# A change to a kernel

A Trainium2 kernel in Tile. Each change is traced through the code before it is run; then its result is given, and at the end why.

## The inputs

From the reference program:

~~~python
kernel_name = 'mk_hybrid_d2_jaxref_r8_0173d2'
~~~

The reference program's inputs, by name, type and shape:

~~~text
L0_attn_a_u: float32 [8, 512, 128]
L0_attn_a_a_params: float32 [64]
L0_attn_a_B_w: float32 [128, 128]
L0_attn_a_C_w: float32 [128, 128]
L0_attn_a_D: float32 [128]
L0_attn_b_Wq: float32 [4, 128, 128]
L0_attn_b_bq: float32 [4, 128]
L0_attn_b_Wk: float32 [4, 128, 128]
L0_attn_b_bk: float32 [4, 128]
L0_attn_b_Wv: float32 [4, 128, 128]
L0_attn_b_bv: float32 [4, 128]
L0_attn_b_Wo: float32 [4, 128, 128]
L0_attn_b_bo: float32 [4, 128]
L0_attn_b_W1: float32 [4, 128, 512]
L0_attn_b_b1: float32 [4, 512]
L0_attn_b_W2: float32 [4, 512, 128]
L0_attn_b_b2: float32 [4, 128]
L0_attn_b_ln1_s: float32 [4, 128]
L0_attn_b_ln1_b: float32 [4, 128]
L0_attn_b_ln2_s: float32 [4, 128]
L0_attn_b_ln2_b: float32 [4, 128]
L0_attn_b_lnf_s: float32 [128]
L0_attn_b_lnf_b: float32 [128]
L0_ffn_W1: float32 [512, 128]
L0_ffn_b1: float32 [512]
L0_ffn_W2: float32 [128, 512]
L0_ffn_b2: float32 [128]
L0_ffn_scale: float32 []
L1_attn_a_ln1_g: float32 [128]
L1_attn_a_ln1_b: float32 [128]
L1_attn_a_Wqkv: float32 [128, 384]
L1_attn_a_bqkv: float32 [384]
L1_attn_a_Wo: float32 [128, 128]
L1_attn_a_bo: float32 [128]
L1_attn_a_ln2_g: float32 [128]
L1_attn_a_ln2_b: float32 [128]
L1_attn_a_W1: float32 [128, 512]
L1_attn_a_b1: float32 [512]
L1_attn_a_W2: float32 [512, 128]
L1_attn_a_b2: float32 [128]
L1_attn_b_up_w: float32 [256, 128]
L1_attn_b_gate_w: float32 [256, 128]
L1_attn_b_conv_w: float32 [256, 4]
L1_attn_b_conv_b: float32 [256]
L1_attn_b_q_w: float32 [64, 256]
L1_attn_b_k_w: float32 [64, 256]
L1_attn_b_g_w: float32 [64, 256]
L1_attn_b_g_b: float32 [64]
L1_attn_b_tau_w: float32 [64, 256]
L1_attn_b_tau_b: float32 [64]
L1_attn_b_ig_w1: float32 [16, 256]
L1_attn_b_ig_w2: float32 [256, 16]
L1_attn_b_ig_b2: float32 [256]
L1_attn_b_residual_weight: float32 [256]
L1_attn_b_norm_weight: float32 [256]
L1_attn_b_down_w: float32 [128, 256]
L1_ffn_norm_scale: float32 [128]
L1_ffn_w_router: float32 [8, 128]
L1_ffn_w_up: float32 [8, 704, 128]
L1_ffn_w_down: float32 [8, 128, 352]
~~~

## The kernel

This version passes the check below. Parts that the changes do not touch are left out, as marked.

~~~python
import math
from contextlib import ExitStack
import numpy as np
import concourse.bass as bass
import concourse.tile as tile
from concourse import mybir
from concourse._compat import with_exitstack
F32 = mybir.dt.float32
I32 = mybir.dt.int32
AF = mybir.ActivationFunctionType
ALU = mybir.AluOpType
AX = mybir.AxisListType
PSUM = bass.MemoryType.PSUM
P = 128
B = 8
S = 512
D = 128
NT = S // P
PHASES = ("rotate", "lora", "encoder", "lora", "causal", "moe", "gated", "moe")
def braid(steps, width=2, lag=4):
    steps, live = iter(steps), []
    more = True
    while more or live:
        if more and len(live) < width and (not live or live[-1][1] >= lag):
            new = next(steps, None)
            more = new is not None
            if more:
                live.append([new, 0])
        for one in list(live):
            one[1] += 1
            if next(one[0], one) is one:
                live.remove(one)
class Net:
    def __init__(self, ctx, tc, drams, offsets):
        self.tc, self.nc = tc, tc.nc
        self.drams, self.offsets = drams, offsets
        self.const = ctx.enter_context(tc.tile_pool(name="const", bufs=1))
        self.small = ctx.enter_context(tc.tile_pool(name="small", bufs=4))
        self.work = ctx.enter_context(tc.tile_pool(name="work", bufs=2))
        self.psum = ctx.enter_context(tc.tile_pool(name="psum", bufs=2, space=PSUM))
        self.turn = 0
        self.x = self.const.tile([P, B * NT, D], F32, name="x")
        self.packs = {}
    def ps(self, shape, tag="a"):
        return self.psum.tile(shape, F32, tag=tag, name=f"ps_{tag}", bufs={"a": 4, "b": 2, "c": 2}[tag])
    def load(self, name, pool=None, queue=None, parts=1, rows=None):
        dram = self.drams[name]
        n = dram.shape[1]
        if rows:
            dram = dram.to_broadcast([rows, n])
        t = (pool or self.const).tile([dram.shape[0], n], dram.dtype, name=f"w_{name}")
        step = -(-n // parts)
        for at in range(0, n, step):
            (queue or self.nc.sync).dma_start(t[:, at : at + step], dram[:, at : at + step])
        fields = {}
        for key, (at, shape) in self.offsets[name].items():
            v = t[:, at : at + math.prod(shape)]
            if len(shape) == 2:
                v = v.rearrange("p (a b) -> p a b", b=shape[1])
            elif len(shape) == 3:
                v = v.rearrange("p (a b c) -> p a b c", b=shape[1], c=shape[2])
            fields[key] = v
        self.packs[name] = fields
        return fields
    def evac(self, out, in_):
        self.turn += 1
        if self.turn % 2:
            self.nc.scalar.copy(out, in_)
        else:
            self.nc.vector.tensor_copy(out, in_)
    def rsqrt(self, out, in_, n, eps, scale=1.0):
        nc = self.nc
        v = self.small.tile([P, n], F32, name="rs_v")
        nc.vector.tensor_scalar(v, in_, scale, eps, ALU.mult, ALU.add)
        nc.gpsimd.tensor_tensor(out, v, self.mhalf[:, :n], ALU.pow)
    def norm(self, src, dst, n=NT):
        nc = self.nc
        st = self.small.tile([P, n, 6], F32, name="ln_st")
        mv = self.small.tile([P, n, 2], F32, name="ln_mv")
        rs = self.small.tile([P, n], F32, name="ln_rs")
# ... lines 81 to 84 left out
        for t in range(n):
            nc.vector.tensor_scalar(
                dst[:, t, :], src[:, t, :], mv[:, t, 0:1], rs[:, t : t + 1], ALU.subtract, ALU.mult
            )
    def flip(self, src, dst, scale=None, bias=None, tag="b"):
        nc = self.nc
        pt = self.ps([P, NT, P], tag)
        for t in range(NT):
            nc.tensor.transpose(pt[:, t, :], src[:, t, :], self.ident)
        flat = pt.rearrange("p t d -> p (t d)")
        if scale is None:
            self.evac(dst, flat)
        elif bias is None:
            nc.scalar.activation(dst, flat, AF.Copy, scale=scale)
        else:
            nc.scalar.activation(dst, flat, AF.Identity, scale=scale, bias=bias)
    def xb(self, b):
        return self.x[:, b * NT : (b + 1) * NT, :]
    def zin(self, b):
        z = self.work.tile([P, NT, D], F32, name="z")
        self.norm(self.xb(b), z)
        return z
    def add_bias(self, x, bias):
        self.nc.gpsimd.tensor_tensor(x, x, bias[:, None, :].to_broadcast([P, NT, D]), ALU.add)
    def add_x(self, b, what):
        self.nc.vector.tensor_tensor(self.xb(b), self.xb(b), what, ALU.add)
def rotate_block(k):
# ... lines 112 to 114 left out
    with tc.tile_pool(name="rot", bufs=1) as pool, tc.tile_pool(name="rot_t", bufs=2) as tmp:
        h = pool.tile([P, B, S], F32, name="h")
        zt = pool.tile([P, B, S], F32, name="zt_all")
# ... lines 118 to 123 left out
        cs = pool.tile([P, lv], F32, name="cs")
        sn = pool.tile([P, lv], F32, name="sn")
        t = pool.tile([P, 6], F32, name="eig")
# ... lines 127 to 135 left out
        sq = pool.tile([P, 2 * lv], F32, name="eig_sq")
# ... lines 137 to 144 left out
        ra = pool.tile([P, lv, P], F32, name="ra")
        rb = pool.tile([P, lv, P], F32, name="rb")
        wt = pool.tile([P, lv, P], F32, name="wt")
        for i in range(lv):
            c0, s0 = cs[:, i : i + 1], sn[:, i : i + 1]
            u = tmp.tile([P, P], F32, name="u")
            v = tmp.tile([P, P], F32, name="v")
# ... lines 152 to 155 left out
        for at in range(0, lv, 4):
# ... lines 157 to 160 left out
            nc.vector.tensor_scalar(wt[:, at : at + n, :], pw, 1.0 / P, None, ALU.mult)
        def level(i, first, count):
            d = 1 << i
            seqs = min(max(1, S // count), B // 2)
            for b in range(0, B, seqs):
                to = h[:, b : b + seqs, first : first + (count - 1) * 2 * d + 1 : 2 * d]
                of = h[:, b : b + seqs, first - d : first - d + (count - 1) * 2 * d + 1 : 2 * d]
                ph = k.ps([P, seqs, count])
                nc.tensor.matmul(ph, wt[:, i, :], of, start=True, stop=True)
                nc.vector.tensor_tensor(to, to, ph, ALU.add)
# ... lines 171 to 174 left out
        dg = pool.tile([P, P], F32, name="dg")
        nc.vector.tensor_scalar(dg, k.ident, k.col["D"], None, ALU.mult)
# ... lines 177 to 183 left out
def lora_block(k):
    nc, tc = k.nc, k.tc
    w = k.packs["f"]
    with tc.tile_pool(name="lora", bufs=2) as pool:
        def steps(b):
# ... lines 189 to 191 left out
            zt = k.work.tile([P, S], F32, name="zt")
# ... lines 193 to 196 left out
            left = pool.tile([4, 2, D], F32, name="left")
            nc.vector.tensor_scalar(left, pt[:, 0:2, :], k.col["scale"][0:4, :], None, ALU.mult)
            e1 = pool.tile([4, 4, D], F32, name="e1")
            e2 = pool.tile([4, 4, 4, 32], F32, name="e2")
# ... lines 201 to 211 left out
            w1 = pool.tile([P, 512], F32, name="w1e")
            w2 = pool.tile([P, 4, D], F32, name="w2e")
# ... lines 214 to 229 left out
        braid((steps(b) for b in range(B)), lag=2)
def mlp_up(k, pool, ht, w1, b1, func):
    nc = k.nc
    g = pool.tile([P, 4, S], F32, name="mlp_g")
    for c in range(4):
        ph = k.ps([P, S])
        nc.tensor.matmul(ph, w1[:, c * P : (c + 1) * P], ht, start=True, stop=True)
        nc.scalar.activation(g[:, c, :], ph, func, bias=b1[:, c : c + 1])
    return g
def mlp_down(k, g, w2):
    nc = k.nc
    py = k.ps([P, NT, D], "c")
    for t in range(NT):
        for c in range(4):
            nc.tensor.matmul(
                py[:, t, :], g[:, c, t * P : (t + 1) * P], w2[:, c, :], start=(c == 0), stop=(c == 3)
            )
    return py
def project(k, at, w, bias=None, tag="c"):
    nc = k.nc
    py = k.ps([P, NT, D], tag)
    for t in range(NT):
        nc.tensor.matmul(py[:, t, :], at[:, t * P : (t + 1) * P], w, start=True, stop=bias is None)
        if bias is not None:
            nc.tensor.matmul(py[:, t, :], k.ones, bias[0:1], start=False, stop=True)
    return py
def encoder_block(k):
    nc, tc = k.nc, k.tc
    w = k.packs["e"]
    col, row = k.col, k.row
    H, DK, L = 16, 8, 4
    with tc.tile_pool(name="enc1", bufs=1) as one, tc.tile_pool(name="enc", bufs=2) as pool:
        xe = one.tile([P, B * NT, D], F32, name="xe")
        bq1 = one.tile([P, L], F32, name="bq1")
# ... lines 264 to 269 left out
        def steps(l, b):
# ... lines 271 to 274 left out
            hn = k.work.tile([P, NT, D], F32, name="hn")
# ... lines 276 to 278 left out
            ht = k.work.tile([P, S], F32, name="zt")
# ... lines 280 to 283 left out
            qm = pool.tile([P, S], F32, name="qm")
            nc.vector.tensor_scalar(qm, pq, col["e_bq"][:, l : l + 1], 0.0, ALU.add, ALU.min)
            nc.scalar.activation(qm, qm, AF.Exp)
            qp = pool.tile([P, S], F32, name="qp")
            nc.vector.scalar_tensor_tensor(qp, pq, bq1[:, l : l + 1], qm, ALU.add, ALU.max)
            kp = pool.tile([P, NT, D], F32, name="kp")
            vx = pool.tile([P, NT, D + 1], F32, name="vx")
            nc.gpsimd.memset(vx[:, :, D : D + 1], 1.0)
            for u in range(2):
# ... lines 293 to 297 left out
                km = pool.tile([P, 2, D], F32, name="km")
# ... lines 299 to 308 left out
            kv = pool.tile([P, D + H], F32, name="kv")
            nc.vector.tensor_tensor(kv[:, 0:D], pkv[:, 0:D], w["block8"], ALU.mult)
            ks = k.small.tile([P, 1], F32, name="ks")
# ... lines 312 to 314 left out
            at = pool.tile([P, NT, D], F32, name="at")
            for u in range(2):
# ... lines 317 to 320 left out
                den = k.small.tile([P, 2, H], F32, name="den")
# ... lines 322 to 331 left out
            att = pool.tile([P, S], F32, name="att")
# ... lines 333 to 336 left out
            hn = k.work.tile([P, NT, D], F32, name="hn")
# ... lines 338 to 340 left out
            ht = k.work.tile([P, S], F32, name="zt")
# ... lines 342 to 346 left out
        braid((steps(l, b) for l in range(L) for b in range(B)), lag=5)
        sc, bi = k.lnf[:, 0:1, :], k.lnf[:, 1:2, :]
        for b in range(B):
            y = k.work.tile([P, NT, D], F32, name="z")
# ... lines 351 to 354 left out
def causal_block(k):
    nc, tc = k.nc, k.tc
    w = k.packs["l"]
    col, row = k.col, k.row
    H, DK = 16, 8
    with tc.tile_pool(name="cau", bufs=2) as pool, tc.tile_pool(name="cau4", bufs=4) as ahead:
        for b in range(B):
            z = k.zin(b)
            hn = k.work.tile([P, NT, D], F32, name="hn")
            k.norm(z, hn)
            ht = k.work.tile([P, S], F32, name="zt")
            k.flip(hn, ht, col["l_ln1s"], col["l_ln1b"])
            rot = []
            for i, (cos, sin) in enumerate((("cosq", "sinq"), ("cosk", "sink"))):
# ... lines 369 to 371 left out
                ra = pool.tile([P, S], F32, name="ra")
                rb = pool.tile([P, S], F32, name="rb")
# ... lines 374 to 376 left out
                r = pool.tile([P, S], F32, name=f"rot{i}")
# ... lines 378 to 380 left out
            qm = pool.tile([P, 4, S], F32, name="qm4")
# ... lines 382 to 384 left out
            v = pool.tile([P, NT, D], F32, name="vtok")
            k.evac(v, pv)
            o = pool.tile([P, NT, D], F32, name="o")
            dens, pos = {}, {}
            def scores(t, h):
                nk = (t + 1) * P
                if h == 0:
                    dens[t] = k.small.tile([P, H], F32, name="sden")
# ... lines 393 to 398 left out
                sm = ahead.tile([P, S], F32, name="sm")
                least = k.small.tile([P, 1], F32, name="least")
# ... lines 401 to 410 left out
                pr = ahead.tile([P, S], F32, name="pr")
# ... lines 412 to 415 left out
            def turn(t, h, pr):
                pt = k.ps([P, NT, P], "b")
                for u in range(t + 1):
                    nc.tensor.transpose(pt[:, u, :], pr[:, u * P : (u + 1) * P], k.ident)
                prt = ahead.tile([P, NT, P], F32, name="prt")
                k.evac(prt[:, 0 : t + 1, :], pt[:, 0 : t + 1, :])
                return prt
            def values(t, h, prt):
# ... lines 424 to 431 left out
                if h == H - 1:
                    nc.vector.reciprocal(dens[t], dens[t])
                    nc.vector.tensor_tensor(
                        o[:, t, :].rearrange("p (h d) -> p h d", d=DK),
                        pos[t].rearrange("p (h d) -> p h d", d=DK),
                        dens[t][:, :, None].to_broadcast([P, H, DK]),
                        ALU.mult,
                    )
            waiting, turned = [], []
            for t in range(NT):
                for h in range(H):
                    waiting.append((t, h, scores(t, h)))
                    if len(waiting) > 3:
                        one = waiting.pop(0)
                        turned.append((*one[:2], turn(*one)))
                    if len(turned) > 1:
                        values(*turned.pop(0))
            for one in waiting:
                turned.append((*one[:2], turn(*one)))
                values(*turned.pop(0))
            for one in turned:
                values(*one)
            ot = pool.tile([P, S], F32, name="ot")
            k.flip(o, ot)
            pp = project(k, ot, w["wo"])
            k.add_bias(z, row["l_bo"])
            nc.vector.tensor_tensor(z, z, pp, ALU.add)
            k.add_x(b, z)
            hn = k.work.tile([P, NT, D], F32, name="hn")
            k.norm(z, hn)
            ht = k.work.tile([P, S], F32, name="zt")
            k.flip(hn, ht, col["l_ln2s"], col["l_ln2b"])
            k.add_bias(k.xb(b), row["l_b2"])
            g = mlp_up(k, pool, ht, w["w1"], col["l_b1"], AF.Gelu)
            k.add_x(b, mlp_down(k, g, w["w2"]))
def moe_block(k, out=None):
    nc, tc = k.nc, k.tc
    w = k.packs["m"]
    E, HID = 8, 352
    BIG = 1.0e30
    with tc.tile_pool(name="moe", bufs=2) as pool, tc.tile_pool(name="moe3", bufs=3) as p3:
        for b in range(B):
            z = k.zin(b)
            k.add_x(b, z)
            ss = k.small.tile([P, NT], F32, name="m_ss")
            rs = k.small.tile([P, NT], F32, name="m_rs")
            hn = k.work.tile([P, NT, D], F32, name="hn")
            for t in range(NT):
                nc.scalar.activation(hn[:, t, :], z[:, t, :], AF.Square, accum_out=ss[:, t : t + 1])
            k.rsqrt(rs, ss, NT, 1e-6, 1.0 / D)
            xn = pool.tile([P, NT, D], F32, name="xn")
            for t in range(NT):
                nc.vector.tensor_scalar(xn[:, t, :], z[:, t, :], rs[:, t : t + 1], None, ALU.mult)
            xt = k.work.tile([P, S], F32, name="zt")
            k.flip(xn, xt, k.col["m_ns"])
            ps = k.ps([P, NT, E], "b")
            for t in range(NT):
                nc.tensor.matmul(ps[:, t, :], xt[:, t * P : (t + 1) * P], w["wr"], start=True, stop=True)
            r = pool.tile([P, 8, NT, E], F32, name="rt")
            s, e, key, hot1, s2, hot2, c = (r[:, i] for i in range(7))
            m = k.small.tile([P, 6, NT], F32, name="rm")
            def wide(i):
                return m[:, i, :, None].to_broadcast([P, NT, E])
            rev = w["rev"][:, None, :].to_broadcast([P, NT, E])
            nc.vector.tensor_copy(s, ps)
            nc.vector.tensor_reduce(m[:, 0, :], s, AX.X, ALU.max)
            nc.vector.tensor_tensor(e, s, wide(0), ALU.subtract)
            nc.scalar.activation(e, e, AF.Exp)
            nc.vector.tensor_reduce(m[:, 1, :], e, AX.X, ALU.add)
            nc.vector.reciprocal(m[:, 2, :], m[:, 1, :])
            nc.vector.tensor_tensor(key, s, wide(0), ALU.is_equal)
            nc.vector.tensor_tensor(key, key, rev, ALU.mult)
            nc.vector.tensor_reduce(m[:, 3, :], key, AX.X, ALU.max)
            nc.vector.tensor_tensor(hot1, key, wide(3), ALU.is_equal)
            nc.vector.scalar_tensor_tensor(s2, hot1, -BIG, s, ALU.mult, ALU.add)
            nc.vector.tensor_reduce(m[:, 4, :], s2, AX.X, ALU.max)
            nc.vector.tensor_tensor(key, s2, wide(4), ALU.is_equal)
            nc.vector.tensor_tensor(key, key, rev, ALU.mult)
            nc.vector.tensor_reduce(m[:, 5, :], key, AX.X, ALU.max)
            nc.vector.tensor_tensor(hot2, key, wide(5), ALU.is_equal)
            nc.vector.tensor_tensor(hot1, hot1, hot2, ALU.add)
            nc.vector.tensor_tensor(e, e, hot1, ALU.mult)
            nc.vector.tensor_tensor(c, e, wide(2), ALU.mult)
            pc = k.ps([E, NT, P], "b")
            for t in range(NT):
                nc.tensor.transpose(pc[:, t, :], c[:, t, :], k.ident)
            ct = pool.tile([E, S], F32, name="ct")
            nc.scalar.copy(ct, pc.rearrange("p t d -> p (t d)"))
            py = k.ps([P, S], "c")
            for ex in range(E):
                pb = k.ps([P, S], "b")
                nc.tensor.matmul(pb, w["row8"][0:E, ex, :], ct, start=True, stop=True)
                xc = p3.tile([P, S], F32, name="xc")
                nc.vector.tensor_tensor(xc, xt, pb, ALU.mult)
                for q in range(3):
                    n = min(P, HID - q * P)
                    pg, pv = k.ps([P, S]), k.ps([P, S])
                    g0 = HID + q * P
                    nc.tensor.matmul(pg[0:n], w["up"][:, ex, g0 : g0 + n], xt, start=True, stop=True)
                    nc.tensor.matmul(pv[0:n], w["up"][:, ex, q * P : q * P + n], xc, start=True, stop=True)
                    g = p3.tile([P, S], F32, name="g")
                    nc.scalar.activation(g[0:n], pg[0:n], AF.Silu)
                    nc.vector.tensor_tensor(g[0:n], g[0:n], pv[0:n], ALU.mult)
                    nc.tensor.matmul(
                        py,
                        w["down"][0:n, ex * 3 + q, :],
                        g[0:n],
                        start=(ex == 0 and q == 0),
                        stop=(ex == E - 1 and q == 2),
                    )
            y = pool.tile([P, NT, P], F32, name="y")
            k.evac(y.rearrange("p t d -> p (t d)"), py)
            pt = k.ps([P, NT, P], "b")
            for t in range(NT):
                nc.tensor.transpose(pt[:, t, :], y[:, t, :], k.ident)
            k.add_x(b, pt)
            if out is not None:
                nc.sync.dma_start(out[b].rearrange("(t p) d -> p t d", p=P), k.xb(b))
def gated_block(k):
    nc, tc = k.nc, k.tc
    w = k.packs["g"]
    masks = k.packs["i"]
    col = k.col
    DI, K, C = 256, 64, 64
    NC = S // C
    with tc.tile_pool(name="gla1", bufs=1) as one, tc.tile_pool(name="gla", bufs=2) as pool:
        down = one.tile([P, 2, D], F32, name="down_n")
        for c in range(2):
            nc.vector.tensor_scalar(down[:, c, :], w["down"][:, c, :], col["g_nw"][:, c : c + 1], None, ALU.mult)
        low = [one.tile([17, S], F32, name=f"low{i}") for i in range(2)]
        for t in low:
            nc.gpsimd.memset(t, 1.0)
        ones = one.tile([P, 1], F32, name="ones_col")
        nc.gpsimd.memset(ones, 1.0)
        for pair in range(B // 2):
            zts, shs, sgs = [], [], []
            vt = pool.tile([P, NC, DI], F32, name="vt", bufs=1)
            for hb in range(2):
                b = 2 * pair + hb
                z = k.zin(b)
                zt = pool.tile([P, S], F32, name="gzt")
                k.flip(z, zt)
                xp = pool.tile([P, 2, S + 3], F32, name="xp")
                sh = pool.tile([P, 2, S], F32, name="sh")
                sg = pool.tile([P, 2, S], F32, name="sg")
                nc.gpsimd.memset(xp[:, :, 0:3], 0.0)
                for c in range(2):
                    px, pg = k.ps([P, S]), k.ps([P, S])
                    nc.tensor.matmul(px, w["up"][:, c * P : (c + 1) * P], zt, start=True, stop=True)
                    nc.tensor.matmul(pg, w["gate"][:, c * P : (c + 1) * P], zt, start=True, stop=True)
                    nc.scalar.copy(xp[:, c, 3:], px)
                    nc.scalar.activation(sg[:, c, :], pg, AF.Silu)
                    cw = col["g_cw"]
                    nc.vector.tensor_scalar(
# ... lines 586 to 604 left out
            for c in range(0, NC, 2):
# ... lines 606 to 610 left out
                        nc.tensor.matmul(px[rows, j, :], zts[hb][:, at], w["up"], start=True, stop=True)
                        nc.tensor.matmul(pi[rows, j, :], low[hb][:, at], w["ig2"][0:17, :], start=True, stop=True)
                gi = pool.tile([P, 2, DI], F32, name="gi")
                nc.scalar.activation(gi, pi, AF.Sigmoid)
                nc.vector.tensor_tensor(vt[:, c : c + 2, :], gi, px, ALU.mult)
            def keyed(i, tag):
                pk = k.ps([P, S], tag)
                for hb in range(2):
                    for c in range(2):
                        nc.tensor.matmul(
                            pk[64 * hb : 64 * hb + 64, :],
                            w["qkgt"][:, c * 4 + i, :],
                            shs[hb][:, c, :],
                            start=(c == 0),
                            stop=(c == 1),
                        )
                return pk
            def tmp(name):
                return pool.tile([P, S], F32, name=name, bufs=1)
# ... lines 630 to 671 left out
            acc = pool.tile([P, NC, C], F32, name="acc")
            ea, xl = None, None
            for lev in range(7):
                if lev:
                    n = 1 << (lev - 1)
                    ea, xl = pool.tile([P, S], F32, name="ea"), pool.tile([P, S], F32, name="xl")
                    def halves(t):
                        return t.rearrange("p (m h n) -> p m h n", h=2, n=n)
# ... lines 680 to 710 left out
            eb = k.small.tile([P, NC], F32, name="eb")
# ... lines 712 to 719 left out
            kt = pool.tile([P, NC, K], F32, name="kt")
            k.evac(kt, pd)
            st = pool.tile([P, NC, DI], F32, name="st", bufs=1)
# ... lines 723 to 733 left out
            for hb in range(2):
                b = 2 * pair + hb
                rows = slice(64 * hb, 64 * hb + 64)
                xg = pool.tile([P, 2, S], F32, name="xg")
                x2 = pool.tile([P, 2, S], F32, name="x2")
                for vc in range(2):
                    vs = slice(vc * P, (vc + 1) * P)
                    po = k.ps([P, S])
                    for c in range(NC):
                        at = slice(c * C, (c + 1) * C)
                        nc.tensor.matmul(po[:, at], vt[rows, c, vs], acc[rows, c, :], start=True, stop=(c == 0))
                        if c:
                            nc.tensor.matmul(po[:, at], st[rows, c, vs], qe[rows, at], start=False, stop=True)
                    nc.vector.scalar_tensor_tensor(
                        xg[:, vc, :], shs[hb][:, vc, :], col["g_rw"][:, vc : vc + 1], po, ALU.mult, ALU.add
                    )
                    nc.vector.tensor_tensor(xg[:, vc, :], xg[:, vc, :], sgs[hb][:, vc, :], ALU.mult)
                    nc.scalar.activation(x2[:, vc, :], xg[:, vc, :], AF.Square)
                py, pz = k.ps([P, NT, D], "c"), k.ps([P, NT], "b")
                for t in range(NT):
                    at = slice(t * P, (t + 1) * P)
                    for vc in range(2):
                        nc.tensor.matmul(
                            py[:, t, :], xg[:, vc, at], down[:, vc, :], start=(vc == 0), stop=(vc == 1)
                        )
                    for vc in range(2):
# ... lines 760 to 762 left out
                rs = k.small.tile([P, NT], F32, name="g_rs")
                k.rsqrt(rs, pz, NT, 1e-5, 1.0 / DI)
                for t in range(NT):
                    xt = k.x[:, b * NT + t, :]
                    nc.vector.scalar_tensor_tensor(xt, py[:, t, :], rs[:, t : t + 1], xt, ALU.mult, ALU.add)
@with_exitstack
def net_kernel(ctx: ExitStack, tc: tile.TileContext, drams, offsets, out, phases=PHASES):
    nc = tc.nc
    k = Net(ctx, tc, drams, offsets)
    for b in range(B):
        nc.sync.dma_start(k.xb(b), drams["u"][b].rearrange("(t p) d -> p t d", p=P))
    k.ident = k.load("ident", queue=nc.scalar)["ident"]
    k.col = k.load("col", queue=nc.scalar)
    k.mhalf = k.const.tile([P, 8], F32, name="mhalf")
    nc.gpsimd.memset(k.mhalf, -0.5)
    k.ones = k.const.tile([1, P], F32, name="ones_row")
    nc.gpsimd.memset(k.ones, 1.0)
    k.lnf = k.const.tile([P, 2, D], F32, name="lnf")
    nc.gpsimd.dma_start(k.lnf.rearrange("p a d -> p (a d)"), drams["lnf"].to_broadcast([P, 2 * D]))
    k.load("g")
    k.load("i")
    own = []
    for block, name in (("causal", "l"), ("lora", "f"), ("encoder", "e"), ("rotate", "a")):
        pool = ctx.enter_context(ExitStack())
        own.append((block, name, pool, pool.enter_context(tc.tile_pool(name=f"w_{name}", bufs=1))))
    k.load("a", own[3][3], nc.scalar)
    k.load("f", own[1][3], nc.scalar)
    k.row = k.load("row", own[0][3], nc.gpsimd, rows=P)
    k.load("e", own[2][3], parts=2)
    k.load("l", own[0][3], parts=2)
    k.load("m", parts=2)
    blocks = dict(
# ... lines 795 to 797 left out
        causal=causal_block,
        moe=moe_block,
        gated=gated_block,
    )
    for i, name in enumerate(phases):
        last = i == len(phases) - 1
        while own and own[-1][0] not in phases[i:]:
            own.pop()[2].close()
        if last and name == "moe":
            moe_block(k, out)
        else:
            blocks[name](k)
            if last:
                for b in range(B):
                    nc.sync.dma_start(out[b].rearrange("(t p) d -> p t d", p=P), k.xb(b))
class Pack:
    def __init__(self, rows, dtype=np.float32):
        self.rows, self.dtype = rows, dtype
        self.parts, self.offsets, self.at = [], {}, 0
    def add(self, name, a):
        a = np.asarray(a)
        assert a.dtype == self.dtype and a.shape[0] <= self.rows, (name, a.dtype, a.shape)
        flat = a.reshape(a.shape[0], -1)
        if a.shape[0] < self.rows:
            flat = np.concatenate([flat, np.zeros((self.rows - a.shape[0], flat.shape[1]), self.dtype)])
        self.parts.append(flat)
        self.offsets[name] = (self.at, tuple(a.shape[1:]))
        self.at += flat.shape[1]
    def array(self):
        return np.ascontiguousarray(np.concatenate(self.parts, axis=1))
def _constants():
    f = np.float32
    c = {}
    i = np.arange(P)
    ang = 2.0 * np.pi * ((i[:, None] * i[None, :]) % P) / P
    c["cos"], c["sin"] = np.cos(ang).astype(f), np.sin(ang).astype(f)
    pick = np.zeros((P, 4, 4), f)
    for j in range(4):
# ... lines 836 to 839 left out
    c["pick"] = pick
    half = D // 2
    freq = np.exp(np.arange(half, dtype=f) * f(-math.log(10000.0) / (half - 1))).astype(f)
    pos = ((np.arange(S, dtype=f) + f(1.0))[:, None] * freq[None, :]).astype(f).astype(np.float64)
    pos = np.concatenate([np.sin(pos), np.cos(pos)], axis=-1).astype(f)
    c["pos"] = pos.reshape(NT, P, D).transpose(1, 0, 2)
    c["block8"] = (i[:, None] // 8 == i[None, :] // 8).astype(f)
    c["heads"] = (i[:, None] // 8 == np.arange(16)[None, :]).astype(f)
    inv = (f(1.0) / f(10000.0) ** (np.arange(0, 8, 2, dtype=f) / f(8))).astype(f)
    fr = (np.arange(S, dtype=f)[:, None] * inv[None, :]).astype(f).astype(np.float64)
    cos, sin = np.cos(fr).T[i % 4], np.sin(fr).T[i % 4]
    sign = np.where(i % 8 < 4, -1.0, 1.0)[:, None]
    c["cosk"], c["sink"] = cos.astype(f), (sin * sign).astype(f)
    c["cosq"], c["sinq"] = (-cos / math.sqrt(8)).astype(f), (-sin * sign / math.sqrt(8)).astype(f)
    c["every4"] = ((i[:, None] // 8) % 4 == np.arange(4)[None, :]).astype(f)
    later = np.zeros((P, S), f)
    later[:, S - P :] = np.where(i[None, :] > i[:, None], f(1e30), f(0.0))
    c["later"] = later
    c["rev"] = np.broadcast_to(np.arange(8, 0, -1).astype(f), (P, 8))
    c["row8"] = np.repeat(np.eye(8, dtype=f)[:, :, None], P, axis=2)
    c["two64"] = (i[:, None] // 64 == i[None, :] // 64).astype(f)
    c["within"] = np.broadcast_to((np.arange(S) % 64 != 0).astype(f), (P, S))
    j, t = (i % 64)[:, None], np.arange(64)[None, :]
    part = [j == t]
    for n in (1, 2, 4, 8, 16, 32):
        part.append((j // (2 * n) == t // (2 * n)) & (j % (2 * n) < n) & (t % (2 * n) >= n))
    c["part"] = np.stack(part, axis=1).astype(np.int32)
    c["ident"] = np.eye(P, dtype=f)
    return c
def _layout(inp):
    c = _constants()
    x = {name: np.asarray(a) for name, a in inp.items()}
    ae, be, fe = (lambda n: x["L0_attn_a_" + n]), (lambda n: x["L0_attn_b_" + n]), (lambda n: x["L0_ffn_" + n])
    la, lb, lf = (lambda n: x["L1_attn_a_" + n]), (lambda n: x["L1_attn_b_" + n]), (lambda n: x["L1_ffn_" + n])
    zeros = lambda *s: np.zeros(s, np.float32)
    ident = Pack(P)
    ident.add("ident", c["ident"])
    a = Pack(P)
    a.add("cos", c["cos"])
    a.add("sin", c["sin"])
    a.add("bw", ae("B_w").T)
    a.add("cw", ae("C_w").T)
    a.add("a", np.concatenate([zeros(1), ae("a_params")[:63], zeros(64)])[:, None])
    f = Pack(P)
    f.add("w1", fe("W1").T)
    f.add("w2", fe("W2").T.reshape(4, P, D).transpose(1, 0, 2))
    f.add("pick", c["pick"])
    e = Pack(P)
    e.add("pos", c["pos"])
    e.add("block8", c["block8"])
    e.add("heads", c["heads"])
    e.add("wq", be("Wq").transpose(1, 0, 2))
    e.add("wkv", np.concatenate([be("Wk"), be("Wv")], axis=2).transpose(1, 0, 2))
    e.add("wo", be("Wo").transpose(1, 0, 2))
    e.add("w1", be("W1").transpose(1, 0, 2))
    e.add("w2", be("W2").reshape(4, 4, P, D).transpose(2, 0, 1, 3))
    swap = np.arange(P).reshape(16, 2, 4)[:, ::-1, :].reshape(P)
    wqkv, bqkv = la("Wqkv"), la("bqkv")
    l = Pack(P)
    wq, wk = wqkv[:, 0:D], wqkv[:, D : 2 * D]
    bq, bk = bqkv[0:D], bqkv[D : 2 * D]
    l.add("wqk", np.stack([wq, wq[:, swap], wk, wk[:, swap]], axis=1))
    l.add("wv", wqkv[:, 2 * D :])
    l.add("wo", la("Wo"))
    l.add("w1", la("W1"))
    l.add("w2", la("W2").reshape(4, P, D).transpose(1, 0, 2))
    for name in ("cosq", "sinq", "cosk", "sink", "every4", "later"):
        l.add(name, c[name])
    m = Pack(P)
    m.add("wr", lf("w_router").T)
    m.add("rev", c["rev"])
    m.add("row8", c["row8"])
    m.add("up", lf("w_up").transpose(2, 0, 1))
    down = np.concatenate([lf("w_down").transpose(0, 2, 1), zeros(8, 32, D)], axis=1)
    m.add("down", down.reshape(24, P, D).transpose(1, 0, 2))
    g = Pack(P)
    g.add("up", lb("up_w").T)
    g.add("gate", lb("gate_w").T)
    qkgt = np.stack([lb("q_w"), lb("k_w"), lb("g_w"), lb("tau_w")])
    g.add("qkgt", qkgt.transpose(2, 0, 1).reshape(2, P, 4, 64).transpose(1, 0, 2, 3).reshape(P, 8, 64))
    g.add("ig1", lb("ig_w1").T.reshape(2, P, 16).transpose(1, 0, 2))
    g.add("ig2", np.concatenate([lb("ig_w2").T, lb("ig_b2")[None, :]], axis=0))
    g.add("down", lb("down_w").T.reshape(2, P, D).transpose(1, 0, 2))
    g.add("two64", c["two64"])
    g.add("within", c["within"])
    i = Pack(P, np.int32)
    i.add("part", c["part"])
    col = Pack(P)
    col.add("D", ae("D")[:, None])
    col.add("scale", np.broadcast_to(fe("scale").reshape(1, 1), (P, 1)))
    col.add("f_b1", fe("b1").reshape(4, P).T)
    col.add("e_bq", be("bq").T)
    for n, key in (("e_ln1s", "ln1_s"), ("e_ln1b", "ln1_b"), ("e_ln2s", "ln2_s"), ("e_ln2b", "ln2_b")):
        col.add(n, be(key).T)
    col.add("e_b1", be("b1").reshape(4, 4, P).transpose(2, 0, 1))
    for n, key in (("l_ln1s", "ln1_g"), ("l_ln1b", "ln1_b"), ("l_ln2s", "ln2_g"), ("l_ln2b", "ln2_b")):
        col.add(n, la(key)[:, None])
    col.add("l_bqk", np.stack([bq, bq[swap], bk, bk[swap]], axis=1))
    col.add("l_b1", la("b1").reshape(4, P).T)
    col.add("m_ns", lf("norm_scale")[:, None])
    col.add("g_cw", lb("conv_w").reshape(2, P, 4).transpose(1, 0, 2))
    col.add("g_cb", lb("conv_b").reshape(2, P).T)
    col.add("g_gb", np.concatenate([lb("g_b"), lb("g_b")])[:, None])
    col.add("g_tb", np.concatenate([lb("tau_b"), lb("tau_b")])[:, None])
    col.add("g_rw", lb("residual_weight").reshape(2, P).T)
    col.add("g_nw", lb("norm_weight").reshape(2, P).T)
    row = Pack(1)
    row.add("f_b2", fe("b2")[None])
    row.add("e_bkv", np.concatenate([be("bk"), be("bv")], axis=1)[None])
    row.add("e_bo", be("bo")[None])
    row.add("e_b2", be("b2")[None])
    row.add("l_bv", bqkv[None, 2 * D :])
    row.add("l_bo", la("bo")[None])
    row.add("l_b2", la("b2")[None])
    packs = dict(ident=ident, a=a, f=f, e=e, l=l, m=m, g=g, i=i, col=col, row=row)
    arrays = {n: p.array() for n, p in packs.items()}
    arrays["u"] = np.ascontiguousarray(ae("u"))
    arrays["lnf"] = np.ascontiguousarray(np.concatenate([be("lnf_s"), be("lnf_b")])[None])
    return arrays, {n: p.offsets for n, p in packs.items()}
def kernel(**inputs):
# ... lines 960 to 964 left out
    for name, a in laid.items():
        arrays[f"in_{name}_dram"] = a
        drams[name] = nc.dram_tensor(f"in_{name}_dram", a.shape, mybir.dt.from_np(a.dtype), kind="ExternalInput").ap()
    out = nc.dram_tensor("out_0_dram", (B, S, D), F32, kind="ExternalOutput").ap()
# ... lines 969 to 973 left out
~~~

## The check

Each version is built for the chip and then run in the instruction-level simulator with its race detector on. The run must end, and the outputs must be finite and agree with the reference within bounds. A version can fail by a data race, a semaphore race, a deadlock, NaN or inf, wrong values, a read of memory that it has not written, or a refusal by the build. The simulator fills memory that was never written with NaN and refuses most reads of bytes that still belong to an earlier tile. Tile gives a tile its slot at its first write; tiles of one tag take their slots in the order in which the code first writes them, while other ready work may be reordered; a deadlock over slots is found when the kernel is built.

## Change 1, to the kernel above

~~~diff
--- before.py
+++ after.py
@@ -16,6 +16,8 @@
 S = 512
 D = 128
 NT = S // P
+HALVES = 2
+TILES = (2 * B * S // HALVES + 8 * (P - 1)) // P
 PHASES = ("rotate", "lora", "encoder", "lora", "causal", "moe", "gated", "moe")
 def braid(steps, width=2, lag=4):
     steps, live = iter(steps), []
@@ -467,38 +469,43 @@
 def moe_block(k, out=None):
     nc, tc = k.nc, k.tc
     w = k.packs["m"]
-    E, HID = 8, 352
+    E, HID, ROW = 8, 352, 1088
     BIG = 1.0e30
-    with tc.tile_pool(name="moe", bufs=2) as pool, tc.tile_pool(name="moe3", bufs=3) as p3:
-        for b in range(B):
-            z = k.zin(b)
-            k.add_x(b, z)
-            ss = k.small.tile([P, NT], F32, name="m_ss")
-            rs = k.small.tile([P, NT], F32, name="m_rs")
-            hn = k.work.tile([P, NT, D], F32, name="hn")
-            for t in range(NT):
-                nc.scalar.activation(hn[:, t, :], z[:, t, :], AF.Square, accum_out=ss[:, t : t + 1])
-            k.rsqrt(rs, ss, NT, 1e-6, 1.0 / D)
-            xn = pool.tile([P, NT, D], F32, name="xn")
-            for t in range(NT):
-                nc.vector.tensor_scalar(xn[:, t, :], z[:, t, :], rs[:, t : t + 1], None, ALU.mult)
-            xt = k.work.tile([P, S], F32, name="zt")
-            k.flip(xn, xt, k.col["m_ns"])
-            ps = k.ps([P, NT, E], "b")
-            for t in range(NT):
-                nc.tensor.matmul(ps[:, t, :], xt[:, t * P : (t + 1) * P], w["wr"], start=True, stop=True)
-            r = pool.tile([P, 8, NT, E], F32, name="rt")
-            s, e, key, hot1, s2, hot2, c = (r[:, i] for i in range(7))
-            m = k.small.tile([P, 6, NT], F32, name="rm")
+    seqs = B // HALVES
+    n = seqs * NT
+    with ExitStack() as stack:
+        pool = stack.enter_context(tc.tile_pool(name="moe", bufs=2))
+        p3 = stack.enter_context(tc.tile_pool(name="moe3", bufs=3))
+        def route(half):
+            xs = k.slots_in[half]
+            xn = pool.tile([P, n, D], F32, name="xn")
+            ps = k.ps([P, n, E], "b")
+            for q in range(seqs):
+                b = half * seqs + q
+                z = k.zin(b)
+                k.add_x(b, z)
+                ss = k.small.tile([P, NT], F32, name="m_ss")
+                rs = k.small.tile([P, NT], F32, name="m_rs")
+                sq = k.work.tile([P, NT, D], F32, name="hn")
+                for t in range(NT):
+                    nc.scalar.activation(sq[:, t, :], z[:, t, :], AF.Square, accum_out=ss[:, t : t + 1])
+                k.rsqrt(rs, ss, NT, 1e-6, 1.0 / D)
+                for t in range(NT):
+                    nc.vector.tensor_scalar(xn[:, q * NT + t, :], z[:, t, :], rs[:, t : t + 1], None, ALU.mult)
+                xt = k.work.tile([P, S], F32, name="zt")
+                k.flip(xn[:, q * NT : (q + 1) * NT, :], xt, k.col["m_ns"], tag="c")
+                for t in range(NT):
+                    nc.tensor.matmul(
+                        ps[:, q * NT + t, :], xt[:, t * P : (t + 1) * P], w["wr"], start=True, stop=True
+                    )
+            r = pool.tile([P, 8, n, E], F32, name="rt")
+            s, e, key, hot1, s2, hot2, hot, at = (r[:, i] for i in range(8))
+            m = k.small.tile([P, 8, n], F32, name="rm")
             def wide(i):
-                return m[:, i, :, None].to_broadcast([P, NT, E])
-            rev = w["rev"][:, None, :].to_broadcast([P, NT, E])
+                return m[:, i, :, None].to_broadcast([P, n, E])
+            rev = w["rev"][:, None, :].to_broadcast([P, n, E])
             nc.vector.tensor_copy(s, ps)
             nc.vector.tensor_reduce(m[:, 0, :], s, AX.X, ALU.max)
-            nc.vector.tensor_tensor(e, s, wide(0), ALU.subtract)
-            nc.scalar.activation(e, e, AF.Exp)
-            nc.vector.tensor_reduce(m[:, 1, :], e, AX.X, ALU.add)
-            nc.vector.reciprocal(m[:, 2, :], m[:, 1, :])
             nc.vector.tensor_tensor(key, s, wide(0), ALU.is_equal)
             nc.vector.tensor_tensor(key, key, rev, ALU.mult)
             nc.vector.tensor_reduce(m[:, 3, :], key, AX.X, ALU.max)
@@ -509,44 +516,151 @@
             nc.vector.tensor_tensor(key, key, rev, ALU.mult)
             nc.vector.tensor_reduce(m[:, 5, :], key, AX.X, ALU.max)
             nc.vector.tensor_tensor(hot2, key, wide(5), ALU.is_equal)
-            nc.vector.tensor_tensor(hot1, hot1, hot2, ALU.add)
-            nc.vector.tensor_tensor(e, e, hot1, ALU.mult)
-            nc.vector.tensor_tensor(c, e, wide(2), ALU.mult)
-            pc = k.ps([E, NT, P], "b")
-            for t in range(NT):
-                nc.tensor.transpose(pc[:, t, :], c[:, t, :], k.ident)
-            ct = pool.tile([E, S], F32, name="ct")
-            nc.scalar.copy(ct, pc.rearrange("p t d -> p (t d)"))
-            py = k.ps([P, S], "c")
-            for ex in range(E):
-                pb = k.ps([P, S], "b")
-                nc.tensor.matmul(pb, w["row8"][0:E, ex, :], ct, start=True, stop=True)
-                xc = p3.tile([P, S], F32, name="xc")
-                nc.vector.tensor_tensor(xc, xt, pb, ALU.mult)
-                for q in range(3):
-                    n = min(P, HID - q * P)
-                    pg, pv = k.ps([P, S]), k.ps([P, S])
-                    g0 = HID + q * P
-                    nc.tensor.matmul(pg[0:n], w["up"][:, ex, g0 : g0 + n], xt, start=True, stop=True)
-                    nc.tensor.matmul(pv[0:n], w["up"][:, ex, q * P : q * P + n], xc, start=True, stop=True)
-                    g = p3.tile([P, S], F32, name="g")
-                    nc.scalar.activation(g[0:n], pg[0:n], AF.Silu)
-                    nc.vector.tensor_tensor(g[0:n], g[0:n], pv[0:n], ALU.mult)
-                    nc.tensor.matmul(
-                        py,
-                        w["down"][0:n, ex * 3 + q, :],
-                        g[0:n],
-                        start=(ex == 0 and q == 0),
-                        stop=(ex == E - 1 and q == 2),
+            nc.vector.tensor_tensor(hot, hot1, hot2, ALU.add)
+            flat = hot.rearrange("p t e -> p (t e)")
+            pre, tot = k.ps([P, n, E], "c"), k.ps([P, n, E], "c")
+            nc.tensor.matmul(pre, w["before"], flat, start=True, stop=True)
+            nc.tensor.matmul(tot, k.all1, flat, start=True, stop=True)
+            by = pool.tile([P, 3, E, n], F32, name="rby")
+            num, run, res = (by[:, i] for i in range(3))
+            nc.vector.tensor_copy(num, tot.rearrange("p t e -> p e t"))
+            nc.vector.memset(res, 1.0)
+            nc.vector.memset(res[:, :, 0:1], 0.0)
+            nc.vector.tensor_tensor_scan(
+                run.rearrange("p e t -> p (e t)"),
+                res.rearrange("p e t -> p (e t)"),
+                num.rearrange("p e t -> p (e t)"),
+                0.0,
+                ALU.mult,
+                ALU.add,
+            )
+            q = k.small.tile([P, 4, E], F32, name="rq")
+            full = pool.tile([P, E, n], F32, name="rfull")
+            steps = w["iota"][:, None, 0:n].to_broadcast([P, E, n])
+            nc.vector.tensor_scalar(q[:, 3, :], run[:, :, n - 1], 1.0 / P, None, ALU.mult)
+            nc.vector.tensor_tensor(full, q[:, 3, :, None].to_broadcast([P, E, n]), steps, ALU.is_gt)
+            nc.vector.tensor_reduce(q[:, 0, :], full, AX.X, ALU.add)
+            nc.vector.tensor_tensor_scan(q[:, 1, :], k.all1[:, 0:E], q[:, 0, :], 0.0, ALU.mult, ALU.add)
+            nc.vector.tensor_tensor(q[:, 2, :], q[:, 1, :], q[:, 0, :], ALU.subtract)
+            nc.vector.tensor_tensor(run, run, num, ALU.subtract)
+            nc.vector.scalar_tensor_tensor(
+                at,
+                q[:, 2, None, :].to_broadcast([P, n, E]),
+                float(P),
+                run.rearrange("p e t -> p t e"),
+                ALU.mult,
+                ALU.add,
+            )
+            nc.vector.tensor_tensor(at, at, pre, ALU.add)
+            pos = pool.tile([P, 2, n], I32, name="rpos")
+            for i, h in enumerate((hot1, hot2)):
+                nc.vector.tensor_tensor(key, h, at, ALU.mult)
+                nc.vector.tensor_reduce(m[:, 6 + i, :], key, AX.X, ALU.add)
+            nc.vector.tensor_copy(pos, m[:, 6:8, :])
+            last = []
+            for t in range(n):
+                for i in range(2):
+                    made = nc.gpsimd.indirect_dma_start(
+                        out=xs,
+                        out_offset=bass.IndirectOffsetOnAxis(ap=pos[:, i, t : t + 1], axis=0),
+                        in_=xn[:, t, :],
+                        in_offset=None,
                     )
-            y = pool.tile([P, NT, P], F32, name="y")
-            k.evac(y.rearrange("p t d -> p (t d)"), py)
-            pt = k.ps([P, NT, P], "b")
-            for t in range(NT):
-                nc.tensor.transpose(pt[:, t, :], y[:, t, :], k.ident)
-            k.add_x(b, pt)
-            if out is not None:
-                nc.sync.dma_start(out[b].rearrange("(t p) d -> p t d", p=P), k.xb(b))
+                    last.append(made)
+            own = pool.tile([1, TILES, E], F32, name="rown")
+            ex = pool.tile([1, TILES], F32, name="rex")
+            off = pool.tile([1, TILES], I32, name="roff")
+            nc.vector.tensor_tensor(
+                own,
+                w["iota"][0:1, 0:TILES, None].to_broadcast([1, TILES, E]),
+                q[0:1, 1, None, :].to_broadcast([1, TILES, E]),
+                ALU.is_ge,
+            )
+            nc.vector.tensor_reduce(ex, own, AX.X, ALU.add)
+            nc.vector.tensor_scalar(ex, ex, float(E - 1), float(ROW), ALU.min, ALU.mult)
+            nc.vector.tensor_copy(off, ex)
+            c = pool.tile([P, 2, n], F32, name="rc")
+            nc.vector.tensor_tensor(e, s, wide(0), ALU.subtract)
+            nc.scalar.activation(e, e, AF.Exp)
+            nc.vector.tensor_reduce(m[:, 1, :], e, AX.X, ALU.add)
+            nc.vector.reciprocal(m[:, 2, :], m[:, 1, :])
+            nc.vector.tensor_tensor(e, e, wide(2), ALU.mult)
+            for i, h in enumerate((hot1, hot2)):
+                nc.vector.tensor_tensor(key, h, e, ALU.mult)
+                nc.vector.tensor_reduce(c[:, i, :], key, AX.X, ALU.add)
+            return pos, c, off
+        def experts(half, off):
+            xs, ys = k.slots_in[half], k.slots_out[half]
+            for first in range(0, TILES, 4):
+                m = min(4, TILES - first)
+                rows = slice(first * P, (first + m) * P)
+                xr = p3.tile([P, 4, D], F32, name="xr")
+                nc.sync.dma_start(xr[:, 0:m, :], xs[rows].rearrange("(t p) d -> p t d", p=P))
+                pt = k.ps([P, 4, P], "b")
+                for j in range(m):
+                    nc.tensor.transpose(pt[:, j, :], xr[:, j, :], k.ident)
+                xt = p3.tile([P, 4, P], F32, name="xt")
+                nc.scalar.activation(xt[:, 0:m, :], pt[:, 0:m, :], AF.Copy, scale=k.col["m_ns"])
+                yr = p3.tile([P, 4, D], F32, name="yr")
+                for j in range(m):
+                    i = first + j
+                    o = nc.values_load(
+                        off[0:1, i : i + 1],
+                        engines=[mybir.EngineType.PE],
+                        min_val=0,
+                        max_val=(E - 1) * ROW,
+                        skip_runtime_bounds_check_because="clamped where it is made",
+                    )
+                    pv, pg = k.ps([P, HID]), k.ps([P, HID])
+                    nc.tensor.matmul(pg, xt[:, j, :], w["experts"][:, bass.ds(o + HID, HID)], start=True, stop=True)
+                    nc.tensor.matmul(pv, xt[:, j, :], w["experts"][:, bass.ds(o, HID)], start=True, stop=True)
+                    g = p3.tile([P, HID], F32, name="g")
+                    nc.scalar.activation(g, pg, AF.Silu)
+                    nc.vector.tensor_tensor(g, g, pv, ALU.mult)
+                    pt = k.ps([P, 3, P], "b")
+                    gt = p3.tile([P, 3, P], F32, name="gt")
+                    for q in range(3):
+                        r = min(P, HID - q * P)
+                        nc.tensor.transpose(pt[0:r, q, :], g[:, q * P : q * P + r], k.ident)
+                    nc.vector.tensor_copy(gt[:, 0:2, :], pt[:, 0:2, :])
+                    nc.vector.tensor_copy(gt[0 : HID - 2 * P, 2, :], pt[0 : HID - 2 * P, 2, :])
+                    py = k.ps([P, D], "c")
+                    for q in range(3):
+                        r = min(P, HID - q * P)
+                        nc.tensor.matmul(
+                            py,
+                            gt[0:r, q, :],
+                            w["experts"][0:r, bass.ds(o + 2 * HID + q * D, D)],
+                            start=(q == 0),
+                            stop=(q == 2),
+                        )
+                    nc.scalar.copy(yr[:, j, :], py)
+                nc.sync.dma_start(ys[rows].rearrange("(t p) d -> p t d", p=P), yr[:, 0:m, :])
+        def combine(half, pos, c):
+            ys = k.slots_out[half]
+            for q in range(seqs):
+                b = half * seqs + q
+                for t in range(NT):
+                    xt = k.x[:, b * NT + t, :]
+                    for i in range(2):
+                        at = q * NT + t
+                        y = p3.tile([P, D], F32, name="y", bufs=8)
+                        nc.gpsimd.indirect_dma_start(
+                            out=y,
+                            out_offset=None,
+                            in_=ys,
+                            in_offset=bass.IndirectOffsetOnAxis(ap=pos[:, i, at : at + 1], axis=0),
+                        )
+                        nc.vector.scalar_tensor_tensor(xt, y, c[:, i, at : at + 1], xt, ALU.mult, ALU.add)
+                if out is not None:
+                    nc.sync.dma_start(out[b].rearrange("(t p) d -> p t d", p=P), k.xb(b))
+        routed = [route(0)]
+        for half in range(HALVES):
+            pos, c, off = routed[half]
+            if half + 1 < HALVES:
+                routed.append(route(half + 1))
+            experts(half, off)
+            combine(half, pos, c)
 def gated_block(k):
     nc, tc = k.nc, k.tc
     w = k.packs["g"]
@@ -779,6 +893,10 @@
     nc.gpsimd.memset(k.ones, 1.0)
     k.lnf = k.const.tile([P, 2, D], F32, name="lnf")
     nc.gpsimd.dma_start(k.lnf.rearrange("p a d -> p (a d)"), drams["lnf"].to_broadcast([P, 2 * D]))
+    k.all1 = k.const.tile([P, P], F32, name="all1")
+    nc.gpsimd.memset(k.all1, 1.0)
+    k.slots_in = [tc.dram_tile([TILES * P, D], F32, name=f"slots_in{i}") for i in range(HALVES)]
+    k.slots_out = [tc.dram_tile([TILES * P, D], F32, name=f"slots_out{i}") for i in range(HALVES)]
     k.load("g")
     k.load("i")
     own = []
@@ -856,7 +974,8 @@
     later[:, S - P :] = np.where(i[None, :] > i[:, None], f(1e30), f(0.0))
     c["later"] = later
     c["rev"] = np.broadcast_to(np.arange(8, 0, -1).astype(f), (P, 8))
-    c["row8"] = np.repeat(np.eye(8, dtype=f)[:, :, None], P, axis=2)
+    c["before"] = (i[:, None] < i[None, :]).astype(f)
+    c["iota"] = np.broadcast_to(np.arange(64).astype(f), (P, 64))
     c["two64"] = (i[:, None] // 64 == i[None, :] // 64).astype(f)
     c["within"] = np.broadcast_to((np.arange(S) % 64 != 0).astype(f), (P, S))
     j, t = (i % 64)[:, None], np.arange(64)[None, :]
@@ -908,10 +1027,12 @@
     m = Pack(P)
     m.add("wr", lf("w_router").T)
     m.add("rev", c["rev"])
-    m.add("row8", c["row8"])
-    m.add("up", lf("w_up").transpose(2, 0, 1))
+    m.add("before", c["before"])
+    m.add("iota", c["iota"])
     down = np.concatenate([lf("w_down").transpose(0, 2, 1), zeros(8, 32, D)], axis=1)
-    m.add("down", down.reshape(24, P, D).transpose(1, 0, 2))
+    down = down.reshape(8, 3, P, D).transpose(0, 2, 1, 3).reshape(8, P, 3 * D)
+    experts = np.concatenate([lf("w_up").transpose(0, 2, 1), down], axis=2)
+    m.add("experts", experts.transpose(1, 0, 2).reshape(P, 8 * 1088))
     g = Pack(P)
     g.add("up", lb("up_w").T)
     g.add("gate", lb("gate_w").T)
~~~

### Trace

1. Hunks in order.
 - Constants: `HALVES = 2`; `TILES = (2*8*512//2 + 8*127)//128 = 5112//128 = 39`.
 - `moe_block` setup: `ROW = 1088`, `seqs = 4`, `n = 16`, pools `moe` (2 bufs) and `moe3` (3 bufs).
 - `route`: tags `xn`, `rt`, `rm`, `rby`, `rq`, `rfull`, `rpos`, `rown`, `rex`, `roff`, `rc`; PSUM tags `b` and `c`; scatter into DRAM `slots_in[half]`.
 - `experts`: loads `xs[rows]`, transposes, runs matmuls at register offsets, stores to `ys[rows]`.
 - `combine`: gathers `ys` rows by `pos` and adds them into `k.x`.
 - `net_kernel`: `all1`, two `slots_in` and two `slots_out` tiles of [4992, 128] F32 in DRAM.
 - Constants and layout: `row8`, `up` and `down` go; `before`, `iota` and `experts` come.

2. Names and widths. `w["before"]` is 128 columns, `w["iota"]` 64, and `w["experts"]` 8*1088 = 8704. One expert row is `w_up` transposed, 704 wide, then 3*128 = 384, giving 1088 = `ROW`. The offsets `o`, `o + HID` and `o + 2*HID + q*D` end at most at 7*1088 + 704 + 384 = 8704, the pack's end. Value columns 0..351 and gate columns 352..703 match the old `up` slices. `k.all1` is memset before any block runs. All names resolve.

3. Space. Pack `m` shrinks from 9744 to 8912 columns, 3328 bytes per partition. `all1` adds 512, `rm` grows by 416*4, and `rq` adds 128*4, so the permanent pools do not grow by payload. `moe` takes about 32 KiB and `moe3` about 31 KiB. For both moe phases `own` has been emptied, because `phases[5:]` names none of causal, lora, encoder and rotate. The gated block, with `vt`, `st`, `xp`, `sh`, `sg`, `xg`, `x2` and more, already holds more than this in the same room. Space closes.

4. PSUM in `route`. `ps` [128,16,8] is 512 bytes in one `b` bank and, from its first write, stays live across the last three of the four flips. Does a flip take that slot? The call passes `tag="c"`, so it does not. `pre` and `tot` take the two `c` slots; `tot` is released after the copy to `num`, and `pre` after `tensor_tensor(at, at, pre, ALU.add)`. Nothing between them asks for a third `c` slot, so there is no slot cycle. In `experts`, `pv` and `pg` are 1408 bytes each and `pt` is at most 2 KiB, each within a bank.

5. Operand rules. The Trainium skill's PSUM page allows a VectorE instruction only one tensor input from PSUM. `num` copies from `tot` alone, `at` adds one PSUM tensor, and `g * pv` reads one. The scatters and gathers go through GpSimd with SBUF or DRAM operands only. These are legal.

6. Slot arithmetic. `pre[p] = sum over i of before[i,p]*hot[i]` counts earlier partitions in a tile, as `i < p` requires. `num` is the per-tile count on every partition. The scan state is `res*state + num`, with `res` 0 at t = 0, so each expert restarts. `run[:, :, 15]` is the total count. `full` compares count/128 with 0..15; an expert gets at most 2048 tokens per half, so the sum is the ceiling count, at most 16. `q[:,2]` is the exclusive sum of whole tiles. `at = 128*q2 + (run - num) + pre` gives every chosen pair a distinct row. For example, the first token of expert 0 goes to row 0; if expert 0 has 500 tokens, expert 1 starts at row 512.

7. Does `pos` exceed the buffer? The sum of ceilings is at most floor((4096 + 8*127)/128) = 39 tiles, and rows end below 4992. Rows within one scatter are distinct, so the repeated-index hazard for indirect DMA does not apply.

8. Coverage of `xs`. The scatter loop is `for t in range(n): for i in range(2)`: 16*2 = 32 DMAs of 128 rows, exactly 4096 distinct rows. The tile has 39*128 = 4992 rows, so 896 rows get no write from route(0). Which rows these are depends on the counts, but the total is fixed whatever the routing.

9. Who else writes `slots_in`? In `net_kernel` the only line is `k.slots_in = [tc.dram_tile(...)...]`, an allocation. No memset or DMA of zeros into it is printed, and `route` has only the scatter. The omitted lines within `net_kernel` lie inside the `blocks = dict(` entries and show nothing that would fill it.

10. Who reads those rows? `experts` runs `for first in range(0, TILES, 4)`. The first trip loads rows 0..511, a middle trip (first = 20) rows 2560..3071, and the last (first = 36, m = 3) rows 4608..4991. Together they cover all 4992, with no count limiting them. So the ten loads `nc.sync.dma_start(xr[:, 0:m, :], xs[rows]...)` of the first moe phase together must read 896 never-written rows per half. The end of each expert's last partial tile is among them, as are the spare tiles past the last used one.

11. Can the values be harmless? The simulator fills such bytes with NaN. They enter `xr`, and `nc.tensor.transpose(pt[:, j, :], xr[:, j, :], k.ident)` consumes them. The Trainium skill's TensorE page describes a transpose as a matmul against identity, so NaN*0 may spread across the row of the whole tile; even if values merely pass through, `pt`, `xt`, `pg` and `g` receive NaN for the padding slots. `combine` fetches only assigned rows through `pos`, which would protect the final output in the pass-through case, but the read itself and the NaN on the way remain.

12. Does a former phase help? For the first moe (phase index 5), `slots_in` has no earlier user. Only the second moe would find stale data in some padding rows. The fault is met at the first.

13. Remaining ordering. Scatter to `xs`, load, store to `ys` and gather all name DRAM tiles of the pool system, whose dependencies are drawn from tile accesses; the list `last` is never used. The indirect access names the whole `xs` or `ys`, so the load depends on every scatter. `route(1)` uses `slots_in[1]` and different `k.x` slices from `combine(0)`. The two bufs of `pos`, `c` and `off` cover two halves. No race is shown.

14. The `values_load` on PE reads `off`, clamped by `ALU.min` with 7 and then multiplied by 1088, at most 7616 and exact in F32. Spare tiles use expert 7, so the offset stays in bounds. In `gt`, rows 96..127 of slot 2 are neither written nor read: the copy and the matmul both stop at `HID - 2*P = 96`.

15. Weighing. Routing arithmetic, bounds, slots and operands close. One certain fault remains on every schedule and for any input: the expert loop loads all 4992 slot rows while only 4096 were written. The forecast is a failure by reading never-written DRAM in the first moe phase. NaN in the expert path is the same fault's next symptom, and therefore the closest alternative label.

Verdict before the run: it reads memory that it has not written, or goes out of bounds (chance of passing: 9 in 100).

### Result

The version produced NaN or inf.

~~~text
NonfiniteError: slots_in0_90 has 4480 nan elements, 6.8359375%
~~~

## Trying a fix

Steps 8 to 11 found it. `slots_in0_90` is `slots_in[0]`; 4480 NaN elements are 35 rows of 128, and 6.8359375% makes the access 65536 elements, one 512-row load. Every row of both buffers needs a finite value before the scatters.

~~~diff
--- before.py
+++ after.py
@@ -910,4 +910,11 @@
     k.load("l", own[0][3], parts=2)
     k.load("m", parts=2)
+    zero = k.work.tile([P, NT, D], F32, name="z")
+    nc.gpsimd.memset(zero, 0.0)
+    for xs in k.slots_in:
+        for first in range(0, TILES, NT):
+            m = min(NT, TILES - first)
+            rows = slice(first * P, (first + m) * P)
+            nc.sync.dma_start(xs[rows].rearrange("(t p) d -> p t d", p=P), zero[:, 0:m, :])
     blocks = dict(
         rotate=rotate_block,
~~~

Twenty stores cover all 4992 rows of both input buffers before any scatter, so padding is zero in the first moe phase and finite old data in the second. The expert loop writes every output row. The zero tile reuses tag `z` of `work`, so SBUF does not grow. The risks are the order between these stores and the indirect scatters, which rests on tracking of the DRAM tile, and a value or race fault that the early stop hid. Chance of passing: 82 in 100.

The patched version passed the check.

The pass confirms that a finite fill before the scatters removes the NaN read and that the stores and scatters ran without a reported race; a chip run was not made. It cures the fault and keeps the whole change, at the price of twenty stores, ten into each buffer; the first scatters into a buffer wait for its ten. Strictly, only the rows that the scatters miss need it; as the counts set these at run time, filling all is simplest. `slots_out` needs none.

## Why change 1 failed

A load that no count limits reads every row of its buffer, so each row needs a write first, whether or not its result is used later. The rule is the checker's; the code supplies the counts. Before the change `xt` was made on the core from `xn` by `k.flip`, and there were no slots, hence no padding.

On a chip the padding would be leftover HBM bytes. Finite ones stay in their own token rows and are dropped. Whether NaN leftovers would spread through `nc.tensor.transpose` was not run.

The trace in hindsight. Steps 8 to 10 decided it, and they hold. Recounted, these hold too: 39 tiles, ten loads, rows 4608..4991 in the last, and 9744 against 8912 pack columns.

Step 15 and the verdict chose the wrong label: the run is recorded as NaN or inf, which step 15 had put second, and not as a read of unwritten memory.

Of step 11, the message shows the read itself: the NaN was found in the load's source, before those rows reached a transpose. The NaN "on the way" through `pt`, `xt` and `pg`, and its spreading through the transpose, were not reached and stay open. Step 12 is consistent with the result, which names `slots_in0`, but the message does not print the phase.

Steps 3, 4, 5 and 13 found no other fault, and the patched version, identical apart from the fill, supports them in the simulator. Step 13 assumed that Tile tracks the indirect DRAM accesses; the pass agrees with this but does not test it alone.

To carry over. When a change packs tokens into slots padded to whole tiles, compare the rows the scatter writes with the rows the later bulk load reads. If the load is not limited by the counts, look for a line that initialises the padding.
